# A change to a kernel

A Trainium2 kernel in raw Bass. Each change is traced through the code before it is run; then its result is given, and at the end why.

## The inputs

From the reference program:

~~~python
kernel_name = 'mk_xattn_ffn_d1_seqx_r8_46d296'
~~~

The reference program's inputs, by name, type and shape:

~~~text
x: float32 [4, 256, 128]
ctx_1024: float32 [4, 1601, 128]
L0_xattn_Wq: float32 [128, 128]
L0_xattn_bq: float32 [128]
L0_xattn_Wk: float32 [128, 128]
L0_xattn_bk: float32 [128]
L0_xattn_Wv: float32 [128, 128]
L0_xattn_bv: float32 [128]
L0_ffn_router_weight: float32 [8, 128]
L0_ffn_router_bias: float32 [8]
L0_ffn_gate_up_proj: float32 [8, 128, 512]
L0_ffn_gate_up_bias: float32 [8, 512]
L0_ffn_down_proj: float32 [8, 256, 128]
L0_ffn_down_bias: float32 [8, 128]
~~~

## The kernel

This version passes the check below. Parts that the changes do not touch are left out, as marked.

~~~python
import numpy as np
import concourse.bass as bass
from concourse import mybir
from contextlib import ExitStack
F32 = mybir.dt.float32
F32R = mybir.dt.float32r
ALU = mybir.AluOpType
ACT = mybir.ActivationFunctionType
AX = mybir.AxisListType
BATCHES, QUERIES, DIM = 4, 256, 128
KEYS = 1601
EXPERTS, HIDDEN, TOP_K = 8, 256, 2
P = 128
TILES = BATCHES * QUERIES // P
TPB = QUERIES // P
KT_FULL = KEYS // P
KT = KT_FULL + 1
K_REST = KEYS - KT_FULL * P
KEYS_EVEN = KEYS + KEYS % 2
# ... lines 20 to 25 left out
SCORE_CHUNKS = [(c * _CW, _CW, _CW) for c in range(3)] + [(3 * _CW, KEYS - 3 * _CW, KEYS_EVEN - 3 * _CW)]
NCH = len(SCORE_CHUNKS)
PREP = [(0, 2), (2, 3), (5, 3)]
CTX_GROUPS = [(t, min(4, KT - t)) for t in range(0, KT, 4)]
PT_GROUPS = [(t, min(2, KT - t)) for t in range(0, KT, 2)]
PAIRS = EXPERTS // 2
HALF = TILES // 2
HTOK = HALF * P
STEPS = 2 * EXPERTS
# ... lines 35 to 53 stand in the diff
            return es.enter_context(nc.sbuf_tensor(name, shape, dt))
        def sem(name):
# ... lines 56 to 71 stand in the diff
        ident = sb("ident", [P, P])
        before = sb("before", [P, EXPERTS, EXPERTS])
        minus_half = sb("minus_half", [P, TILES])
        e_base = sb("e_base", [P, HALF * EXPERTS])
# ... lines 76 to 81 left out
        mv2 = sb("mv2", [P, TILES, 2])
        ve2 = sb("ve2", [P, TILES])
        rstd2 = sb("rstd2", [P, TILES])
        xn2 = sb("xn2", [P, TILES, DIM])
        xT = sb("xT", [P, TILES * P])
        qT = sb("qT", [P, TILES * P])
# ... lines 88 to 99 left out
        oT = sb("oT", [P, TPB * P])
        xb = sb("xb", [P, TILES, DIM])
        x1 = sb("x1", [P, TILES, DIM])
        x2_hi = sb("x2_hi", [P, TILES * P], F32R)
        x2_lo = sb("x2_lo", [P, TILES * P], F32R)
        wr_hi = sb("wr_hi", [P, EXPERTS], F32R)
        wr_lo = sb("wr_lo", [P, EXPERTS], F32R)
        logit = sb("logit", [P, TILES, EXPERTS])
        lmax = sb("lmax", [P, TILES])
        ex = sb("ex", [P, TILES, EXPERTS])
# ... lines 110 to 115 left out
        w_scaled = sb("w_scaled", [P, TILES * EXPERTS])
# ... lines 117 to 121 left out
        act_t = [old[:].rearrange("p (c t) -> p c t", c=2) for old in (xT, qT)]
        y_sb = xn2[:].rearrange("p (k t) d -> p k (t d)", k=2)
        out_sb = xn
        S = [es.enter_context(nc.psum_tensor(f"S{i}", [P, 512], F32)) for i in range(4)]
        T = [es.enter_context(nc.psum_tensor(f"T{i}", [P, 512], F32)) for i in range(2)]
# ... lines 127 to 135 stand in the diff
        var2_ready, rstd2_ready, xn2_ready = sem("var2_ready"), sem("rstd2_ready"), sem("xn2_ready")
        xT_done, xT_copied, q_done, q_copied = sem("xT_done"), sem("xT_copied"), sem("q_done"), sem("q_copied")
        g_done, g_hi_ready, g_lo_ready, clip_ready = sem("g_done"), sem("g_hi_ready"), sem("g_lo_ready"), sem("clip_ready")
        t_done, t_free = [sem("t_done0"), sem("t_done1")], [sem("t_free0"), sem("t_free1")]
        ct_hi_ready = sem("ct_hi_ready")
        s_done, s_free = sem("s_done"), sem("s_free")
        negmax_ready, clipped, p_ready = sem("negmax_ready"), sem("clipped"), sem("p_ready")
        o_done, oT_copied, v_done, x1_ready = sem("o_done"), sem("oT_copied"), sem("v_done"), sem("x1_ready")
        xb_ready, inv_ready = sem("xb_ready"), sem("inv_ready")
        x2_done, x2_hi_ready, x2_lo_ready = sem("x2_done"), sem("x2_hi_ready"), sem("x2_lo_ready")
        r_done, logit_ready, ldiff_ready, exp_ready = sem("r_done"), sem("logit_ready"), sem("ldiff_ready"), sem("exp_ready")
        route_ready = sem("route_ready")
        chain = sem("chain")
        w_ready = sem("w_ready")
        w_hi_ready = sem("w_hi_ready")
        gub1_ready = sem("gub1_ready")
# ... lines 152 to 157 stand in the diff
        out_v = out.rearrange("b (t p) d -> p (b t) d", p=P)
        SETUP_CONSTS = 6
# ... lines 160 to 177 stand in the diff
            nc.gpsimd.memset(minus_half[:], -0.5).then_inc(const_ready, 1)
            pool.wait_ge(const_ready, 2)
            nc.gpsimd.affine_select(out=ident[:], in_=ident[:], compare_op=ALU.not_equal, fill=1.0, base=0,
                                    pattern=[[-1, P]], channel_multiplier=1).then_inc(const_ready, 1)
            def inverse_root(dst, src, n, ready, k, then):
                pool.wait_ge(ready, k)
                nc.gpsimd.tensor_tensor(dst, src, minus_half[:, 0:n], ALU.pow).then_inc(then, 1)
            inverse_root(rstd[:, 0:TPB], ve[:, 0:TPB], TPB, var_ready, 1, rstd_ready)
            inverse_root(rstd[:, TPB:TILES], ve[:, TPB:TILES], TILES - TPB, var_ready, 2, rstd_ready)
            nc.gpsimd.memset(e_base[:], E_BASE).then_inc(const_ready, 1)
            nc.gpsimd.memset(before[:], 1.0).then_inc(const_ready, 1)
# ... lines 189 to 196 stand in the diff
                inverse_root(rstd2[:, s], ve2[:, s], TPB, var2_ready, b + 1, rstd2_ready)
            pool.wait_ge(ldiff_ready, 2)
            nc.gpsimd.tensor_tensor(ex[:, HALF:TILES, :], e_base[:].rearrange("p (t e) -> p t e", e=EXPERTS),
                                    logit[:, HALF:TILES, :], ALU.pow).then_inc(exp_ready, 1)
            def add_expert(step, k):
                _, h = PAIR_STEPS[k]
                pool.wait_ge(y_scaled, step + 1)
                acc = x1[:, h * HALF:(h + 1) * HALF, :].rearrange("p t d -> p (t d)")
                if not isinstance(step, int) or step >= 1:
                    pool.wait_ge(y_added, step)
# ... lines 207 to 226 stand in the diff
                t0, n = PREP[j]
                act.wait_ge(q_done, j + 1)
                act.wait_ge(bq_scaled, 1)
                nc.scalar.activation(qT[:, t0 * P:(t0 + n) * P], M[:, 0:n * P], ACT.Identity, bias=bqs_sb[:],
                                     scale=SCALE).then_inc(q_copied, 1)
            def copy_xT(j):
                t0, n = PREP[j]
                act.wait_ge(xT_done, j + 1)
                nc.scalar.activation(xT[:, t0 * P:(t0 + n) * P], M[:, 0:n * P], ACT.Copy).then_inc(xT_copied, 1)
            def split_g(j):
                t0, n = PREP[j]
                act.wait_ge(g_done, j + 1)
                nc.scalar.activation(g_hi[:, t0 * P:(t0 + n) * P], M[:, 0:n * P], ACT.Copy).then_inc(g_hi_ready, 1)
            def split_ctx(b, g):
                t0, n = CTX_GROUPS[g]
                bank, before_it = T_USE["ctx", b, g]
# ... lines 243 to 251 left out
            def copy_pT(b, g):
                t0, n = PT_GROUPS[g]
                bank, before_it = T_USE["pt", b, g]
                rows = P if t0 < KT_FULL else K_REST
                act.wait_ge(t_done[bank], before_it + 1)
                nc.scalar.activation(pT[0:rows, t0:t0 + n, :].rearrange("p t q -> p (t q)"), T[bank][0:rows, 0:n * TPB * P],
                                     ACT.Copy).then_inc(t_free[bank], 1)
            def copy_oT(b):
                act.wait_ge(o_done, b + 1)
                nc.scalar.activation(oT[:], O[:, 0:TPB * P], ACT.Copy).then_inc(oT_copied, 1)
            def split_x2(b):
                act.wait_ge(x2_done, b + 1)
                nc.scalar.activation(x2_hi[:, b * QUERIES:(b + 1) * QUERIES], M[:, 0:QUERIES], ACT.Copy).then_inc(x2_hi_ready, 1)
            copy_xT(0)
            split_ctx(0, 0)
            split_ctx(0, 1)
            evict_q(0)
            split_ctx(0, 2)
# ... lines 270 to 281 stand in the diff
                    split_ctx(b + 1, 2)
# ... lines 283 to 309 stand in the diff
                    if not isinstance(step, int) or step >= 2:
                        act.wait_ge(act_ready, step * 2 - 2)
                    nc.scalar.activation(up[:, k % 2, ih, :], S[2 * ih + 1][:], ACT.Identity,
                                         bias=gub1_sb[:, bass.ds(col + 2 + ih, 1)]).then_inc(up_copied, 1)
                    act.wait_ge(gate_copied, step * 2 + ih + 1)
                    nc.scalar.activation(gate[:, k % 2, ih, :], gate[:, k % 2, ih, :], ACT.Silu,
                                         scale=ALPHA).then_inc(silu_ready, 1)
            def scale_y(step, k, e):
                _, h = PAIR_STEPS[k]
                act.wait_ge(y_done, step + 1)
                if not isinstance(step, int) or step >= 2:
                    act.wait_ge(y_added, step - 1)
                for t in range(HALF):
                    n = h * HALF + t
# ... lines 324 to 331 stand in the diff
                e, h = PAIR_STEPS[k]
                act.wait_ge(route_ready, h + 1)
                scale_y(k, k, e)
                s = k + 2
                expert(s, s % 4, (s // 4 * 2 + PAIR_STEPS[s % 4][0]) * 4)
            with act.Fori(1, PAIRS - 1) as i:
                for k in range(4):
                    scale_y(i * 4 + k, k, i * 2 + PAIR_STEPS[k][0])
                    s = k + 2
# ... lines 341 to 347 stand in the diff
                if k == 0:
                    for h, bank in enumerate((O, M)):
                        act.wait_ge(wT_done, h + 1)
                        nc.scalar.activation(wT[:, h * HTOK:(h + 1) * HTOK], bank[0:EXPERTS, :], ACT.Copy).then_inc(wT_copied, 1)
        @block.vector
        def _(dve):
            links = [0]
            def link(ins):
                links[0] += 1
                ins.then_inc(chain, 1)
                dve.wait_ge(chain, links[0])
            def moments(src, st, m, v, t0, n, then):
                for t in range(t0, t0 + n):
                    ins = nc.vector.bn_stats(st[:, t, :], src[:, t, :])
# ... lines 362 to 366 left out
            def normalise(dst, src, m, r, t0, n, ready, k, then):
                dve.wait_ge(ready, k)
                for t in range(t0, t0 + n):
                    ins = nc.vector.tensor_scalar(dst[:, t, :], src[:, t, :], m[:, t, 0:1], r[:, t:t + 1],
                                                  ALU.subtract, ALU.mult)
                ins.then_inc(then, 1)
            def split_g(j):
                t0, n = PREP[j]
                s = slice(t0 * P, (t0 + n) * P)
                dve.wait_ge(g_hi_ready, j + 1)
                nc.vector.tensor_tensor(g_lo[:, s], M[:, 0:n * P], g_hi[:, s].bitcast(F32), ALU.subtract)
                nc.vector.tensor_scalar(clip_hi[:, t0:t0 + n], M[:, 3 * P:3 * P + n], -1.0, CLIP, ALU.mult, ALU.add)
                nc.vector.tensor_scalar(row_max[:, t0:t0 + n, NCH], M[:, 3 * P:3 * P + n], -1.0, -CLIP,
                                        ALU.mult, ALU.add).then_inc(g_lo_ready, 1)
            def split_ctx(b, g):
                t0, n = CTX_GROUPS[g]
                bank, _ = T_USE["ctx", b, g]
                w = min(n * P, KEYS - t0 * P)
                s = slice(t0 * P, t0 * P + w)
# ... lines 386 to 392 stand in the diff
                    if b >= 1:
                        dve.wait_ge(p_ready, n - TPB + 1)
                for c in chunks:
                    c0, w, _ = SCORE_CHUNKS[c]
                    dve.wait_ge(s_done, n * NCH + c + 1)
# ... lines 398 to 403 stand in the diff
                                            ALU.max).then_inc(clipped, 1)
            def residual(b):
                s = slice(b * TPB, (b + 1) * TPB)
                dve.wait_ge(p_ready, (b + 1) * TPB)
                link(nc.vector.reciprocal(inv_sum[:, s], row_sum[:, s]))
                dve.wait_ge(v_done, b + 1)
                dve.wait_ge(xb_ready, 1)
                for q in range(TPB):
                    n = b * TPB + q
# ... lines 413 to 418 stand in the diff
                s = slice(b * QUERIES, (b + 1) * QUERIES)
                dve.wait_ge(x2_hi_ready, b + 1)
                nc.vector.tensor_tensor(x2_lo[:, s], M[:, 0:QUERIES], x2_hi[:, s].bitcast(F32),
                                        ALU.subtract).then_inc(x2_lo_ready, 1)
# ... lines 423 to 431 stand in the diff
                dve.wait_ge(logit_ready, (h + 1) * HALF // TPB)
                link(nc.vector.tensor_reduce(lmax[:, s], logit[:, s, :], AX.X, ALU.max))
                nc.vector.tensor_tensor(logit[:, s, :], logit[:, s, :], lmax[:, s].unsqueeze(2).to_broadcast(over),
                                        ALU.subtract).then_inc(ldiff_ready, 1)
            def route(h):
                s = slice(h * HALF, (h + 1) * HALF)
                dve.wait_ge(exp_ready, h + 1)
# ... lines 439 to 455 left out
            def split_w(e, buf):
# ... lines 457 to 459 left out
                nc.vector.tensor_tensor(w_lo[buf][:], src, w_hi[buf][:].bitcast(F32), ALU.subtract).then_inc(w_ready, 1)
            def prep_of(n):
                return next(j for j, (t0, m) in enumerate(PREP) if t0 <= n < t0 + m)
            for i in range(2):
                nc.vector.memset(ct_hi[i][:, KEYS:KEYS_EVEN].bitcast(F32), 0.0)
                ins = nc.vector.memset(ct_lo[i][:, KEYS:KEYS_EVEN].bitcast(F32), 0.0)
            nc.vector.memset(inv_sum[:, 0:1], 0.0).then_inc(pad_ready, 1)
# ... lines 467 to 473 stand in the diff
            split_ctx(0, 0)
            split_ctx(0, 1)
            normalise(xn, x_sb, mv, rstd, *PREP[1], rstd_ready, 2, xn_ready)
            split_ctx(0, 2)
# ... lines 478 to 519 stand in the diff
                    nc.vector.tensor_scalar(gate[:, k % 2, ih, :], S[2 * ih][:], gub_sb[:, bass.ds(col + ih, 1)], LIMIT,
                                            ALU.add, ALU.min).then_inc(gate_copied, 1)
                    dve.wait_ge(up_copied, step * 2 + ih + 1)
                    nc.vector.tensor_scalar(up[:, k % 2, ih, :], up[:, k % 2, ih, :], 1.0 + LIMIT, 1.0 - LIMIT,
                                            ALU.min, ALU.max).then_inc(up_clipped, 1)
                if split is not None:
                    dve.wait_ge(gu_done, step * 4 + 4)
                    split_w(split, k % 2)
                for ih in range(2):
                    dve.wait_ge(up_clipped, step * 2 + ih + 1)
                    dve.wait_ge(silu_ready, step * 2 + ih + 1)
                    if not isinstance(step, int) or step >= 2:
# ... lines 532 to 538 stand in the diff
            add_router_bias(last)
            route_differences(1)
            expert(2, 2, 0, split=2)
            route(1)
            expert(3, 3, 4, split=3)
            with dve.Fori(1, PAIRS - 1) as i:
                for k in range(4):
                    e, h = PAIR_STEPS[k]
                    expert(i * 4 + k, k, i * 8 + e * 4, split=i * 2 + 2 + e if h == 1 else None)
            i = PAIRS - 1
            for k in range(4):
# ... lines 550 to 559 stand in the diff
                nc.tensor.matmul(dst, a_hi, b_hi, start=True, stop=False)
                nc.tensor.matmul(dst, a_hi, b_lo, start=False, stop=False)
                return nc.tensor.matmul(dst, a_lo, b_hi, start=False, stop=True)
            def transpose_xn(j):
# ... lines 564 to 569 left out
                for t in range(n):
                    ins = nc.tensor.transpose(M[:, t * P:(t + 1) * P], xn[:, t0 + t, :], ident[:])
# ... lines 572 to 584 stand in the diff
                ins.then_inc(g_done, 1)
            def transpose_ctx(b, g):
                t0, n = CTX_GROUPS[g]
                bank, before_it = T_USE["ctx", b, g]
                pe.wait_ge(ctx_in_s[b], 32)
                if before_it:
                    pe.wait_ge(t_free[bank], before_it)
                for t in range(t0, t0 + n):
                    rows = P if t < KT_FULL else K_REST
                    ins = nc.tensor.transpose(T[bank][:, (t - t0) * P:(t - t0) * P + rows], ctx_sb[b][0:rows, t, :],
                                              ident[0:rows, 0:rows])
                ins.then_inc(t_done[bank], 1)
            def scores(b, q, chunks):
# ... lines 598 to 612 left out
            def transpose_p(b, g):
                t0, n = PT_GROUPS[g]
                bank, before_it = T_USE["pt", b, g]
                pe.wait_ge(p_ready, (b + 1) * TPB)
                pe.wait_ge(t_free[bank], before_it)
                for t in range(t0, t0 + n):
                    rows = P if t < KT_FULL else K_REST
                    for q in range(TPB):
                        at = ((t - t0) * TPB + q) * P
                        ins = nc.tensor.transpose(T[bank][0:rows, at:at + P], pr[:, b % 2, q, t * P:t * P + rows], ident[:])
                ins.then_inc(t_done[bank], 1)
            def weighted_sum(b, g):
                t0, n = PT_GROUPS[g]
                bank, before_it = T_USE["pt", b, g]
                pe.wait_ge(t_free[bank], before_it + 1)
                if g == 0 and b:
                    pe.wait_ge(x1_ready, b)
                for t in range(t0, t0 + n):
                    rows = P if t < KT_FULL else K_REST
                    ins = nc.tensor.matmul(O[:, 0:TPB * P], ctx_sb[b][0:rows, t, :], pT[0:rows, t, :],
                                           start=(t == 0), stop=(t == KT - 1))
# ... lines 634 to 643 stand in the diff
                if b:
                    pe.wait_ge(logit_ready, b)
                for q in range(TPB):
                    ins = nc.tensor.transpose(M[:, q * P:(q + 1) * P], xn2[:, b * TPB + q, :], ident[:])
                ins.then_inc(x2_done, 1)
            def router(b):
                pe.wait_ge(x2_lo_ready, b + 1)
                for q in range(TPB):
                    tok = slice((b * TPB + q) * P, (b * TPB + q + 1) * P)
                    ins = three(M[:, q * EXPERTS:(q + 1) * EXPERTS], x2_hi[:, tok], x2_lo[:, tok], wr_hi[:], wr_lo[:])
                ins.then_inc(r_done, 1)
            transpose_xn(0)
            transpose_ctx(0, 0)
            transpose_ctx(0, 1)
            project_q(0)
# ... lines 659 to 706 stand in the diff
                buf = k % 2
                if ih == 0:
                    pe.wait_ge(w_ready, loads)
                for part in range(2):
                    if isinstance(step, int) and step == 0:
                        if ih == 0 and part == 0:
                            pe.wait_ge(s_free, TILES * NCH)
                    else:
# ... lines 715 to 721 stand in the diff
                    pe.wait_ge(y_scaled, step - 1)
                for t in range(HALF):
                    for ih in range(2):
                        if t == 0:
# ... lines 726 to 742 stand in the diff
            with pe.Fori(1, PAIRS - 1) as i:
                for k in range(4):
                    down(i * 4 + k, k, i * 2 + PAIR_STEPS[k][0])
                    s = k + 2
                    for ih in range(2):
# ... lines 748 to 754 stand in the diff
                        gate_up(i * 4 + s, s, ih, i * 2 + PAIR_STEPS[s][0] + 1)
                if k == 0:
                    pe.wait_ge(logit_ready, BATCHES)
                    pe.wait_ge(route_ready, 2)
                    for h, bank in enumerate((O, M)):
                        for t in range(HALF):
# ... lines 761 to 767 stand in the diff
                            n = h * HALF + t
                            ins = nc.tensor.matmul(bank[:, t * DIM:(t + 1) * DIM], wT[:, n * P:(n + 1) * P], db_sb[:],
                                                   start=True, stop=True)
                        ins.then_inc(db_done, 1)
def kernel(x, ctx_1024, L0_xattn_Wq, L0_xattn_bq, L0_xattn_Wk, L0_xattn_bk, L0_xattn_Wv, L0_xattn_bv,
           L0_ffn_router_weight, L0_ffn_router_bias, L0_ffn_gate_up_proj, L0_ffn_gate_up_bias,
           L0_ffn_down_proj, L0_ffn_down_bias):
    import concourse.bacc as bacc
# ... lines 776 to 788 stand in the diff
    out = nc.dram_tensor("out_x", (BATCHES, QUERIES, DIM), F32, kind="ExternalOutput").ap()
    build(nc, *args, out)
    r = run_bass_kernel_spmd(nc, [arrays], core_ids=[0])
    return r.results[0]["out_x"]
~~~

## The check

Each version is built for the chip and then run in the instruction-level simulator with its race detector on. The run must end, and the outputs must be finite and agree with the reference within bounds. A version can fail by a data race, a semaphore race, a deadlock, NaN or inf, wrong values, a read of memory that it has not written, or a refusal by the build. The simulator fills memory that was never written with NaN and refuses most reads of bytes that still belong to an earlier tile. The race detector takes semaphore waits and drains, with what follows from them, as order. Queue order serves between TensorE's matmuls and transposes, except in the row-tile case below; on another engine it does not order a compute instruction's write after an earlier compute instruction's read, whatever the distance. It also counts as data races, when nothing orders them, two engines on one PSUM bank and 32-partition quadrant, reads included; two matmuls from different row tiles of one tiling mode into one bank and quadrant; and two Pool instructions in which different Q7 cores both read or both write the same 16 partitions, the cores being counted from each operand's start partition. A wait on an engine's compute instruction covers its earlier compute instructions. Most reads of SBUF or PSUM bytes last written under another tensor's name are refused, padding included.

## Change 1, to the kernel above

~~~diff
--- before.py
+++ after.py
@@ -35,19 +35,17 @@
 PAIR_STEPS = [(0, 0), (1, 0), (0, 1), (1, 1)]
 def _transpose_bank_uses():
     order = [("ctx", 0, g) for g in range(len(CTX_GROUPS))]
-    for b in range(BATCHES):
-        if b + 1 < BATCHES:
-            order += [("ctx", b + 1, g) for g in range(len(CTX_GROUPS))]
-        if b >= 1:
-            order += [("pt", b - 1, g) for g in range(len(PT_GROUPS))]
-    order += [("pt", BATCHES - 1, g) for g in range(len(PT_GROUPS))]
+    for b in range(BATCHES + 1):
+        for ctx_part, pt_part in (((0, 1), (0, 1, 2, 3)), ((2, 3), (4, 5, 6))):
+            order += [("ctx", b + 1, g) for g in ctx_part if b + 1 < BATCHES]
+            order += [("pt", b - 1, g) for g in pt_part if b >= 1]
     seen, found = [0, 0], {}
     for kind, b, g in order:
         found[kind, b, g] = (g % 2, seen[g % 2])
         seen[g % 2] += 1
     return found, seen
 T_USE, T_TOTAL = _transpose_bank_uses()
-def build(nc, x, ctx_in, wq, wkT, bqk, wv, bv, wrT, rb, gu, gub, dn, db, out):
+def build(nc, x, ctx_in, att_w, more_w, rows, gu, dn, db, out):
     es = ExitStack()
     with es:
         def sb(name, shape, dt=F32):
@@ -56,16 +54,14 @@
             return es.enter_context(nc.semaphore(name))
         x_sb = sb("x_sb", [P, TILES, DIM])
         ctx_sb = [sb(f"ctx_sb{b}", [P, KT, DIM]) for b in range(BATCHES)]
-        wq_sb = sb("wq_sb", [P, DIM])
-        wkT_sb = sb("wkT_sb", [P, DIM])
-        bqk_sb = sb("bqk_sb", [P, 2])
-        wv_sb = sb("wv_sb", [P, DIM])
+        att_sb = sb("att_sb", [P, 2 * DIM + 2])
+        wq_sb, wkT_sb, bqk_sb = att_sb[:, 0:DIM], att_sb[:, DIM:2 * DIM], att_sb[:, 2 * DIM:2 * DIM + 2]
+        more_sb = sb("more_sb", [P, DIM + EXPERTS + EXPERTS * 4])
+        wv_sb, wr_sb, gub_sb = more_sb[:, 0:DIM], more_sb[:, DIM:DIM + EXPERTS], more_sb[:, DIM + EXPERTS:]
+        rows_sb = sb("rows_sb", [P, DIM + EXPERTS])
+        bv_sb, rb_sb = rows_sb[:, 0:DIM], rows_sb[:, DIM:DIM + EXPERTS]
         bqs_sb = sb("bqs_sb", [P, 1])
-        bv_sb = sb("bv_sb", [P, DIM])
-        wr_sb = sb("wr_sb", [P, EXPERTS])
-        rb_sb = sb("rb_sb", [P, EXPERTS])
         gu_sb = sb("gu_sb", [P, EXPERTS * 2 * HIDDEN])
-        gub_sb = sb("gub_sb", [P, EXPERTS * 4])
         gub1_sb = sb("gub1_sb", [P, EXPERTS * 4])
         dn_sb = sb("dn_sb", [P, EXPERTS * 2 * DIM])
         db_sb = sb("db_sb", [EXPERTS, DIM])
@@ -127,9 +123,9 @@
         O = es.enter_context(nc.psum_tensor("O", [P, 512], F32))
         M = es.enter_context(nc.psum_tensor("M", [P, 512], F32))
         bq_scaled = sem("bq_scaled")
-        x0_in, x1_in, qk_in, route_in = sem("x0_in"), sem("x1_in"), sem("qk_in"), sem("route_in")
+        x0_in, x1_in, att_in, more_in = sem("x0_in"), sem("x1_in"), sem("att_in"), sem("more_in")
         ctx_in_s = [sem(f"ctx_in{b}") for b in range(BATCHES)]
-        v_in, gu_in, dn_in, out_done = sem("v_in"), sem("gu_in"), sem("dn_in"), sem("out_done")
+        rows_in, db_in, gu_in, dn_in, out_done = sem("rows_in"), sem("db_in"), sem("gu_in"), sem("dn_in"), sem("out_done")
         const_ready = sem("const_ready")
         pad_ready = sem("pad_ready")
         var_ready, rstd_ready, xn_ready = sem("var_ready"), sem("rstd_ready"), sem("xn_ready")
@@ -152,6 +148,7 @@
         gu_done, gate_copied, up_copied = sem("gu_done"), sem("gate_copied"), sem("up_copied")
         silu_ready, up_clipped, act_ready = sem("silu_ready"), sem("up_clipped"), sem("act_ready")
         y_done, y_scaled, y_added = sem("y_done"), sem("y_scaled"), sem("y_added")
+        bias_added, y_tile_done = sem("bias_added"), sem("y_tile_done")
         wT_done, wT_copied, db_done, out_ready = sem("wT_done"), sem("wT_copied"), sem("db_done"), sem("out_ready")
         block = es.enter_context(nc.Block())
         x_v = x.rearrange("b (t p) d -> p (b t) d", p=P)
@@ -160,18 +157,24 @@
         @block.sync
         def _(sp):
             sp.dma_start(x_sb[:, 0:TPB], x_v[:, 0:TPB]).then_inc(x0_in, 16)
-            sp.dma_start(x_sb[:, TPB:TILES], x_v[:, TPB:TILES]).then_inc(x1_in, 16)
             for b in range(BATCHES):
                 sp.dma_start(ctx_sb[b][:, 0:KT_FULL, :],
                              ctx_in[b, 0:KT_FULL * P, :].rearrange("(p t) d -> p t d", t=KT_FULL)).then_inc(ctx_in_s[b], 16)
                 sp.dma_start(ctx_sb[b][0:K_REST, KT_FULL, :], ctx_in[b, KT_FULL * P:KEYS, :]).then_inc(ctx_in_s[b], 16)
+                if b == 0:
+                    sp.dma_start(x_sb[:, TPB:TILES], x_v[:, TPB:TILES]).then_inc(x1_in, 16)
+                    sp.dma_start(rows_sb[:], rows.partition_broadcast(P)).then_inc(rows_in, 16)
+                    sp.dma_start(more_sb[:], more_w).then_inc(more_in, 16)
             sp.dma_start(gu_sb[:].rearrange("p (e n) -> p e n", e=EXPERTS), gu.rearrange("e h n -> h e n")).then_inc(gu_in, 16)
             sp.dma_start(dn_sb[:].rearrange("p (e c h) -> p e c h", e=EXPERTS, c=2),
                          dn.rearrange("e (c p) h -> p e c h", p=P)).then_inc(dn_in, 16)
-            for h in range(2):
-                sp.wait_ge(out_ready, h + 1)
-                sp.dma_start(out_v[:, h * HALF:(h + 1) * HALF], out_sb[:, h * HALF:(h + 1) * HALF]).then_inc(out_done, 16)
-            sp.wait_ge(out_done, 32)
+            sp.dma_start(db_sb[:], db).then_inc(db_in, 16)
+            sp.wait_ge(out_ready, 1)
+            sp.dma_start(out_v[:, 0:HALF], out_sb[:, 0:HALF]).then_inc(out_done, 16)
+            for t in range(HALF, TILES, 2):
+                sp.wait_ge(out_ready, t - HALF + 3)
+                sp.dma_start(out_v[:, t:t + 2], out_sb[:, t:t + 2]).then_inc(out_done, 16)
+            sp.wait_ge(out_done, 48)
         @block.gpsimd
         def _(pool):
             nc.gpsimd.memset(ident[:], 0.0).then_inc(const_ready, 1)
@@ -189,8 +192,8 @@
             pool.wait_ge(const_ready, 5)
             nc.gpsimd.affine_select(out=before[:], in_=before[:], compare_op=ALU.is_gt, fill=0.0, base=0,
                                     pattern=[[1, EXPERTS], [-1, EXPERTS]], channel_multiplier=0).then_inc(const_ready, 1)
-            pool.wait_ge(v_in, 32)
-            nc.gpsimd.tensor_tensor(xb[:], x_sb[:], bv_sb[:].unsqueeze(1).to_broadcast([P, TILES, DIM]),
+            pool.wait_ge(rows_in, 16)
+            nc.gpsimd.tensor_tensor(xb[:], x_sb[:], bv_sb.unsqueeze(1).to_broadcast([P, TILES, DIM]),
                                     ALU.add).then_inc(xb_ready, 1)
             for b in range(BATCHES):
                 s = slice(b * TPB, (b + 1) * TPB)
@@ -207,20 +210,14 @@
                 nc.gpsimd.tensor_tensor(acc, acc, y_sb[:, k % 2, :], ALU.add).then_inc(y_added, 1)
             for k in range(4):
                 add_expert(k, k)
-            with pool.Fori(1, PAIRS) as i:
+            with pool.Fori(1, PAIRS - 1) as i:
                 for k in range(4):
                     add_expert(i * 4 + k, k)
+            for k in range(3):
+                add_expert((PAIRS - 1) * 4 + k, k)
         @block.scalar
         def _(act):
-            act.dma_start(wq_sb[:], wq).then_inc(qk_in, 16)
-            act.dma_start(wkT_sb[:], wkT).then_inc(qk_in, 16)
-            act.dma_start(bqk_sb[:], bqk).then_inc(qk_in, 16)
-            act.dma_start(wv_sb[:], wv).then_inc(v_in, 16)
-            act.dma_start(bv_sb[:], bv.partition_broadcast(P)).then_inc(v_in, 16)
-            act.dma_start(wr_sb[:], wrT).then_inc(route_in, 16)
-            act.dma_start(rb_sb[:], rb.partition_broadcast(P)).then_inc(route_in, 16)
-            act.dma_start(gub_sb[:], gub).then_inc(route_in, 16)
-            act.dma_start(db_sb[:], db).then_inc(route_in, 16)
+            act.dma_start(att_sb[:], att_w).then_inc(att_in, 16)
             act.wait_ge(pad_ready, 1)
             nc.scalar.activation(neg_max[:, 0:1], inv_sum[:, 0:1], ACT.Exp)
             def evict_q(j):
@@ -270,12 +267,17 @@
             split_ctx(0, 3)
             split_g(0)
             for b in range(BATCHES):
-                if b + 1 < len(PREP):
-                    copy_xT(b + 1)
                 if b + 1 < BATCHES:
                     split_ctx(b + 1, 0)
                     split_ctx(b + 1, 1)
+                if b + 1 < len(PREP):
+                    copy_xT(b + 1)
+                if b >= 1:
+                    for g in range(3):
+                        copy_pT(b - 1, g)
                 exponentials(b, 0)
+                if b >= 1:
+                    copy_pT(b - 1, 3)
                 if b + 1 < len(PREP):
                     evict_q(b + 1)
                 if b + 1 < BATCHES:
@@ -283,27 +285,17 @@
                     split_ctx(b + 1, 3)
                 if b + 1 < len(PREP):
                     split_g(b + 1)
+                if b >= 2:
+                    split_x2(b - 2)
                 if b >= 1:
-                    copy_pT(b - 1, 0)
-                    copy_pT(b - 1, 1)
+                    for g in range(4, len(PT_GROUPS)):
+                        copy_pT(b - 1, g)
                 exponentials(b, 1)
                 if b >= 1:
-                    copy_pT(b - 1, 2)
-                    copy_pT(b - 1, 3)
-                    if b >= 2:
-                        split_x2(b - 2)
-                    for g in range(4, len(PT_GROUPS)):
-                        copy_pT(b - 1, g)
                     copy_oT(b - 1)
             last = BATCHES - 1
-            for g in range(len(PT_GROUPS)):
-                copy_pT(last, g)
-                if g == 2:
-                    act.wait_ge(ldiff_ready, 1)
-                    nc.scalar.activation(ex[:, 0:HALF, :], logit[:, 0:HALF, :], ACT.Exp).then_inc(exp_ready, 1)
-                if g == 5:
-                    split_x2(last - 1)
-            copy_oT(last)
+            act.wait_ge(ldiff_ready, 1)
+            nc.scalar.activation(ex[:, 0:HALF, :], logit[:, 0:HALF, :], ACT.Exp).then_inc(exp_ready, 1)
             def expert(step, k, col):
                 for ih in range(2):
                     act.wait_ge(gu_done, step * 4 + 2 * ih + 2)
@@ -324,8 +316,14 @@
                     ins = nc.scalar.activation(y_sb[:, k % 2, t * DIM:(t + 1) * DIM], T[k % 2][:, t * DIM:(t + 1) * DIM],
                                                ACT.Copy, scale=w_scaled[:, bass.ds(e * TILES + n, 1)])
                 ins.then_inc(y_scaled, 1)
+            for g in range(3):
+                copy_pT(last, g)
             act.wait_ge(gub1_ready, 1)
             expert(0, 0, 0)
+            for g in range(3, len(PT_GROUPS)):
+                copy_pT(last, g)
+            split_x2(last - 1)
+            copy_oT(last)
             split_x2(last)
             expert(1, 1, 4)
             for k in range(4):
@@ -341,7 +339,8 @@
                     expert(i * 4 + s, s % 4, i * 8 + (s // 4 * 2 + PAIR_STEPS[s % 4][0]) * 4)
             i = PAIRS - 1
             for k in range(4):
-                scale_y(i * 4 + k, k, i * 2 + PAIR_STEPS[k][0])
+                if k < 3:
+                    scale_y(i * 4 + k, k, i * 2 + PAIR_STEPS[k][0])
                 s = k + 2
                 if s < 4:
                     expert(i * 4 + s, s, (i * 2 + PAIR_STEPS[s][0]) * 4)
@@ -386,7 +385,7 @@
                 dve.wait_ge(ct_hi_ready, b * len(CTX_GROUPS) + g + 1)
                 nc.vector.tensor_tensor(ct_lo[b % 2][:, s], T[bank][:, 0:w], ct_hi[b % 2][:, s].bitcast(F32),
                                         ALU.subtract).then_inc(t_free[bank], 1)
-            def clip_scores(b, q, chunks):
+            def clip_scores(b, q, chunks, between):
                 n = b * TPB + q
                 if chunks[0] == 0:
                     dve.wait_ge(g_lo_ready, prep_of(n) + 1)
@@ -398,6 +397,7 @@
                     nc.vector.tensor_scalar(sc[:, q, c0:c0 + w], S[c][:, 0:w], clip_hi[:, n:n + 1], None, ALU.min, ALU.max,
                                             accum_out=row_max[:, n, c:c + 1]).then_inc(s_free, 1)
                 if chunks[-1] == NCH - 1:
+                    between()
                     dve.wait_ge(s_free, (n + 1) * NCH)
                     nc.vector.tensor_reduce(neg_max[:, n:n + 1], row_max[:, n, :], AX.X, ALU.max, negate=True).then_inc(negmax_ready, 1)
                     nc.vector.tensor_scalar(sc[:, q, 0:KEYS], sc[:, q, 0:KEYS], row_max[:, n, NCH:NCH + 1], None,
@@ -413,6 +413,7 @@
                     ins = nc.vector.scalar_tensor_tensor(x1[:, n, :], O[:, q * DIM:(q + 1) * DIM], inv_sum[:, n:n + 1],
                                                          xb[:, n, :], ALU.mult, ALU.add)
                 ins.then_inc(x1_ready, 1)
+            def residual_moments(b):
                 dve.wait_ge(x1_ready, b + 1)
                 moments(x1, stats2, mv2, ve2, b * TPB, TPB, var2_ready)
             def split_x2(b):
@@ -423,9 +424,9 @@
             def add_router_bias(b):
                 s = slice(b * TPB, (b + 1) * TPB)
                 dve.wait_ge(r_done, b + 1)
-                dve.wait_ge(route_in, 64)
+                dve.wait_ge(rows_in, 16)
                 nc.vector.tensor_tensor(logit[:, s, :], M[:, 0:TPB * EXPERTS].rearrange("p (t e) -> p t e", e=EXPERTS),
-                                        rb_sb[:].unsqueeze(1).to_broadcast([P, TPB, EXPERTS]), ALU.add).then_inc(logit_ready, 1)
+                                        rb_sb.unsqueeze(1).to_broadcast([P, TPB, EXPERTS]), ALU.add).then_inc(logit_ready, 1)
             over = [P, HALF, EXPERTS]
             def route_differences(h):
                 s = slice(h * HALF, (h + 1) * HALF)
@@ -467,7 +468,7 @@
             dve.wait_ge(x0_in, 16)
             moments(x_sb, stats, mv, ve, 0, TPB, var_ready)
             normalise(xn, x_sb, mv, rstd, 0, TPB, rstd_ready, 1, xn_ready)
-            dve.wait_ge(qk_in, 48)
+            dve.wait_ge(att_in, 16)
             nc.vector.tensor_scalar(bqs_sb[:], bqk_sb[:, 0:1], SCALE, None, ALU.mult).then_inc(bq_scaled, 1)
             dve.wait_ge(x1_in, 16)
             moments(x_sb, stats, mv, ve, TPB, TILES - TPB, var_ready)
@@ -478,42 +479,41 @@
             split_ctx(0, 3)
             split_g(0)
             for b in range(BATCHES):
-                clip_scores(b, 0, range(NCH))
                 if b + 1 < BATCHES:
                     split_ctx(b + 1, 0)
                     split_ctx(b + 1, 1)
+                def after_first():
+                    if b >= 2:
+                        residual(b - 2)
+                def after_second():
+                    if b + 1 < len(PREP):
+                        split_g(b + 1)
+                    if b >= 2:
+                        split_x2(b - 2)
+                clip_scores(b, 0, range(NCH), after_first)
                 if b >= 2:
-                    residual(b - 2)
-                clip_scores(b, 1, range(NCH))
-                if b >= 2:
-                    normalise(xn2, x1, mv2, rstd2, (b - 2) * TPB, TPB, rstd2_ready, b - 1, xn2_ready)
+                    residual_moments(b - 2)
                 if b + 1 < BATCHES:
                     split_ctx(b + 1, 2)
                     split_ctx(b + 1, 3)
-                if b + 1 < len(PREP):
-                    split_g(b + 1)
+                if b >= 2:
+                    normalise(xn2, x1, mv2, rstd2, (b - 2) * TPB, TPB, rstd2_ready, b - 1, xn2_ready)
+                clip_scores(b, 1, range(NCH), after_second)
                 if b == 0:
                     normalise(xn, x_sb, mv, rstd, *PREP[2], rstd_ready, 2, xn_ready)
-                    dve.wait_ge(route_in, 64)
-                    nc.vector.tensor_scalar(gub1_sb[:], gub_sb[:], 1.0, None, ALU.add).then_inc(gub1_ready, 1)
-                    link(nc.vector.tensor_copy(wr_hi[:], wr_sb[:]))
-                    nc.vector.tensor_tensor(wr_lo[:], wr_sb[:], wr_hi[:].bitcast(F32), ALU.subtract)
+                    dve.wait_ge(more_in, 16)
+                    nc.vector.tensor_scalar(gub1_sb[:], gub_sb, 1.0, None, ALU.add).then_inc(gub1_ready, 1)
+                    link(nc.vector.tensor_copy(wr_hi[:], wr_sb))
+                    nc.vector.tensor_tensor(wr_lo[:], wr_sb, wr_hi[:].bitcast(F32), ALU.subtract)
                 if b == 1:
                     dve.wait_ge(gu_in, 16)
                     split_w(0, 0)
                     split_w(1, 1)
                 if b >= 2:
-                    split_x2(b - 2)
                     add_router_bias(b - 2)
                 if b == BATCHES - 1:
                     route_differences(0)
             last = BATCHES - 1
-            residual(last - 1)
-            normalise(xn2, x1, mv2, rstd2, (last - 1) * TPB, TPB, rstd2_ready, last, xn2_ready)
-            split_x2(last - 1)
-            add_router_bias(last - 1)
-            route(0)
-            residual(last)
             def expert(step, k, col, split=None):
                 for ih in range(2):
                     dve.wait_ge(gu_done, step * 4 + 2 * ih + 1)
@@ -532,7 +532,15 @@
                         dve.wait_ge(y_done, step - 1)
                     nc.vector.tensor_tensor(act_t[k % 2][:, ih, :], up[:, k % 2, ih, :], gate[:, k % 2, ih, :],
                                             ALU.mult).then_inc(act_ready, 1)
+            residual(last - 1)
+            residual_moments(last - 1)
             expert(0, 0, 0)
+            normalise(xn2, x1, mv2, rstd2, (last - 1) * TPB, TPB, rstd2_ready, last, xn2_ready)
+            route(0)
+            split_x2(last - 1)
+            add_router_bias(last - 1)
+            residual(last)
+            residual_moments(last)
             normalise(xn2, x1, mv2, rstd2, last * TPB, TPB, rstd2_ready, BATCHES, xn2_ready)
             split_x2(last)
             expert(1, 1, 4)
@@ -550,10 +558,18 @@
                 expert(i * 4 + k, k, i * 8 + PAIR_STEPS[k][0] * 4)
             for h, bank in enumerate((O, M)):
                 dve.wait_ge(db_done, h + 1)
-                dve.wait_ge(y_added, STEPS - 2 + 2 * h)
+                dve.wait_ge(y_added, STEPS - 2 + h)
                 s = slice(h * HALF, (h + 1) * HALF)
-                nc.vector.tensor_tensor(out_sb[:, s, :], bank[:].rearrange("p (t d) -> p t d", d=DIM), x1[:, s, :],
-                                        ALU.add).then_inc(out_ready, 1)
+                dst = out_sb if h == 0 else x1
+                nc.vector.tensor_tensor(dst[:, s, :], bank[:].rearrange("p (t d) -> p t d", d=DIM), x1[:, s, :],
+                                        ALU.add).then_inc(out_ready if h == 0 else bias_added, 1)
+            dve.wait_ge(bias_added, 1)
+            for t in range(HALF):
+                n = HALF + t
+                dve.wait_ge(y_tile_done, t + 1)
+                w = (EXPERTS - 1) * TILES + n
+                nc.vector.scalar_tensor_tensor(out_sb[:, n, :], T[1][:, t * DIM:(t + 1) * DIM], w_scaled[:, w:w + 1],
+                                               x1[:, n, :], ALU.mult, ALU.add).then_inc(out_ready, 1)
         @block.tensor
         def _(pe):
             def three(dst, a_hi, a_lo, b_hi, b_lo):
@@ -572,13 +588,13 @@
                 ins.then_inc(xT_done, 1)
             def project_q(j):
                 t0, n = PREP[j]
-                pe.wait_ge(qk_in, 48)
+                pe.wait_ge(att_in, 16)
                 pe.wait_ge(xT_copied, j + 1)
-                nc.tensor.matmul(M[:, 0:n * P], wq_sb[:], xT[:, t0 * P:(t0 + n) * P], start=True, stop=True).then_inc(q_done, 1)
+                nc.tensor.matmul(M[:, 0:n * P], wq_sb, xT[:, t0 * P:(t0 + n) * P], start=True, stop=True).then_inc(q_done, 1)
             def fold_keys(j):
                 t0, n = PREP[j]
                 pe.wait_ge(q_copied, j + 1)
-                nc.tensor.matmul(M[:, 0:n * P], wkT_sb[:], qT[:, t0 * P:(t0 + n) * P], start=True, stop=True)
+                nc.tensor.matmul(M[:, 0:n * P], wkT_sb, qT[:, t0 * P:(t0 + n) * P], start=True, stop=True)
                 for t in range(n):
                     ins = nc.tensor.matmul(M[:, 3 * P + t:3 * P + t + 1], qT[:, (t0 + t) * P:(t0 + t + 1) * P],
                                            bqk_sb[:, 1:2], start=True, stop=True)
@@ -634,10 +650,10 @@
                 if t == KT - 1:
                     ins.then_inc(o_done, 1)
             def project_v(b):
-                pe.wait_ge(v_in, 32)
+                pe.wait_ge(more_in, 16)
                 pe.wait_ge(oT_copied, b + 1)
                 for q in range(TPB):
-                    ins = nc.tensor.matmul(O[:, q * DIM:(q + 1) * DIM], oT[:, q * P:(q + 1) * P], wv_sb[:], start=True, stop=True)
+                    ins = nc.tensor.matmul(O[:, q * DIM:(q + 1) * DIM], oT[:, q * P:(q + 1) * P], wv_sb, start=True, stop=True)
                 ins.then_inc(v_done, 1)
             def transpose_x2(b):
                 pe.wait_ge(xn2_ready, b + 1)
@@ -659,48 +675,43 @@
             transpose_ctx(0, 2)
             transpose_ctx(0, 3)
             fold_keys(0)
+            def sum_part(b, part):
+                if part == 0:
+                    transpose_p(b, 0)
+                    transpose_p(b, 1)
+                for g in range(3) if part == 0 else range(3, len(PT_GROUPS)):
+                    if part == 1 and g + 1 < len(PT_GROUPS):
+                        transpose_p(b, g + 1)
+                    weighted_sum(b, g)
+                    if part == 0 and g < 2:
+                        transpose_p(b, g + 2)
             for b in range(BATCHES):
+                if b + 1 < BATCHES:
+                    transpose_ctx(b + 1, 0)
+                    transpose_ctx(b + 1, 1)
                 scores(b, 0, range(0, 2))
                 if b >= 2:
                     project_v(b - 2)
                 scores(b, 0, range(2, NCH))
                 if b + 1 < len(PREP):
                     transpose_xn(b + 1)
-                if b + 1 < BATCHES:
-                    transpose_ctx(b + 1, 0)
-                    transpose_ctx(b + 1, 1)
-                scores(b, 1, range(0, 2))
+                if b >= 1:
+                    sum_part(b - 1, 0)
                 if b + 1 < len(PREP):
                     project_q(b + 1)
-                scores(b, 1, range(2, NCH))
                 if b + 1 < BATCHES:
                     transpose_ctx(b + 1, 2)
                     transpose_ctx(b + 1, 3)
+                scores(b, 1, range(NCH))
                 if b + 1 < len(PREP):
                     fold_keys(b + 1)
+                if b >= 2:
+                    transpose_x2(b - 2)
                 if b >= 1:
-                    transpose_p(b - 1, 0)
-                    transpose_p(b - 1, 1)
-                    for g in range(len(PT_GROUPS)):
-                        weighted_sum(b - 1, g)
-                        if g + 2 < len(PT_GROUPS):
-                            transpose_p(b - 1, g + 2)
-                        if b >= 2 and g == 1:
-                            transpose_x2(b - 2)
-                        if b >= 2 and g == 4:
-                            router(b - 2)
+                    sum_part(b - 1, 1)
+                if b >= 2:
+                    router(b - 2)
             last = BATCHES - 1
-            project_v(last - 1)
-            transpose_p(last, 0)
-            transpose_p(last, 1)
-            for g in range(len(PT_GROUPS)):
-                weighted_sum(last, g)
-                if g + 2 < len(PT_GROUPS):
-                    transpose_p(last, g + 2)
-                if g == 3:
-                    transpose_x2(last - 1)
-                if g == 5:
-                    router(last - 1)
             def gate_up(step, k, ih, loads):
                 _, h = PAIR_STEPS[k]
                 tok = slice(h * HTOK, (h + 1) * HTOK)
@@ -715,7 +726,7 @@
                         pe.wait_ge(up_copied if part else gate_copied, step * 2 + ih - 1)
                     col = slice((part * 2 + ih) * P, (part * 2 + ih + 1) * P)
                     three(S[2 * ih + part][:], w_hi[buf][:, col], w_lo[buf][:, col], x2_hi[:, tok], x2_lo[:, tok]).then_inc(gu_done, 1)
-            def down(step, k, e):
+            def down(step, k, e, tiles_apart=False):
                 if isinstance(step, int) and step < 2:
                     pe.wait_ge(t_free[k % 2], T_TOTAL[k % 2])
                 else:
@@ -726,17 +737,26 @@
                             pe.wait_ge(act_ready, step * 2 + ih + 1)
                         ins = nc.tensor.matmul(T[k % 2][:, t * DIM:(t + 1) * DIM], act_t[k % 2][:, ih, t * P:(t + 1) * P],
                                                dn_sb[:, bass.ds((e * 2 + ih) * DIM, DIM)], start=(ih == 0), stop=(ih == 1))
-                ins.then_inc(y_done, 1)
+                    if tiles_apart:
+                        ins.then_inc(y_tile_done, 1)
+                if not tiles_apart:
+                    ins.then_inc(y_done, 1)
             gate_up(0, 0, 0, 1)
+            gate_up(0, 0, 1, 1)
+            project_v(last - 1)
+            sum_part(last, 0)
+            sum_part(last, 1)
+            transpose_x2(last - 1)
+            gate_up(1, 1, 0, 2)
             project_v(last)
-            gate_up(0, 0, 1, 1)
-            gate_up(1, 1, 0, 2)
+            router(last - 1)
             gate_up(1, 1, 1, 2)
-            transpose_x2(last)
-            router(last)
             pe.wait_ge(dn_in, 16)
             for k in range(4):
                 down(k, k, PAIR_STEPS[k][0])
+                if k == 0:
+                    transpose_x2(last)
+                    router(last)
                 s = k + 2
                 for ih in range(2):
                     gate_up(s, s % 4, ih, s // 4 * 2 + PAIR_STEPS[s % 4][0] + 1)
@@ -748,7 +768,7 @@
                         gate_up(i * 4 + s, s % 4, ih, i * 2 + s // 4 * 2 + PAIR_STEPS[s % 4][0] + 1)
             i = PAIRS - 1
             for k in range(4):
-                down(i * 4 + k, k, i * 2 + PAIR_STEPS[k][0])
+                down(i * 4 + k, k, i * 2 + PAIR_STEPS[k][0], tiles_apart=(k == 3))
                 s = k + 2
                 if s < 4:
                     for ih in range(2):
@@ -761,7 +781,7 @@
                             ins = nc.tensor.transpose(bank[0:EXPERTS, t * P:(t + 1) * P], w_route[:, h * HALF + t, :], ident[:])
                         ins.then_inc(wT_done, 1)
                 if k == 1:
-                    pe.wait_ge(route_in, 64)
+                    pe.wait_ge(db_in, 16)
                     for h, bank in enumerate((O, M)):
                         pe.wait_ge(wT_copied, h + 1)
                         for t in range(HALF):
@@ -776,13 +796,13 @@
     from concourse.bass_utils import run_bass_kernel_spmd
     a = np.ascontiguousarray
     arrays = {
-        "in_x": a(x), "in_ctx": a(ctx_1024), "in_wq": a(L0_xattn_Wq), "in_wkT": a(np.asarray(L0_xattn_Wk).T),
-        "in_bqk": a(np.stack([np.asarray(L0_xattn_bq), np.asarray(L0_xattn_bk)], axis=1)),
-        "in_wv": a(L0_xattn_Wv), "in_bv": a(L0_xattn_bv),
-        "in_wrT": a(np.asarray(L0_ffn_router_weight).T), "in_rb": a(L0_ffn_router_bias),
-        "in_gu": a(L0_ffn_gate_up_proj),
-        "in_gub": a(np.asarray(L0_ffn_gate_up_bias).reshape(EXPERTS * 4, P).T),
-        "in_dn": a(L0_ffn_down_proj), "in_db": a(L0_ffn_down_bias),
+        "in_x": a(x), "in_ctx": a(ctx_1024),
+        "in_att_w": a(np.concatenate([L0_xattn_Wq, np.asarray(L0_xattn_Wk).T, np.asarray(L0_xattn_bq)[:, None],
+                                      np.asarray(L0_xattn_bk)[:, None]], axis=1)),
+        "in_more_w": a(np.concatenate([L0_xattn_Wv, np.asarray(L0_ffn_router_weight).T,
+                                       np.asarray(L0_ffn_gate_up_bias).reshape(EXPERTS * 4, P).T], axis=1)),
+        "in_rows": a(np.concatenate([L0_xattn_bv, L0_ffn_router_bias])),
+        "in_gu": a(L0_ffn_gate_up_proj), "in_dn": a(L0_ffn_down_proj), "in_db": a(L0_ffn_down_bias),
     }
     nc = bacc.Bacc("TRN2", target_bir_lowering=False, num_devices=1)
     args = [nc.dram_tensor(n, v.shape, mybir.dt.from_np(v.dtype), kind="ExternalInput").ap() for n, v in arrays.items()]
~~~

### Trace

1. Hunks in order.
- `T_USE` order is now ctx 0,1, pt 0–3, ctx 2,3, pt 4–6 per trip; `build` takes packed inputs.
- `att_sb` [128,258], `more_sb` [128,168] and `rows_sb` [128,136] replace single tiles; the old names become slices.
- New semaphores: `att_in`, `more_in`, `rows_in`, `db_in`, `bias_added`, `y_tile_done`.
- SP: loads are reordered; three stores; `out_done` 48.
- Pool: `xb` waits `rows_in`; `add_expert` runs steps 0–14.
- ACT: one DMA; loop and tail reordered; `scale_y` of step 15 removed.
- DVE: `between()` in `clip_scores`; `residual_moments` split off; loop and tail reordered; new ending reads `T[1]` per tile.
- PE: new waits; `sum_part`; loop and tail reordered; `down(..., tiles_apart)`; `db_in`.
- Host: arrays are concatenated.

2. Packed loads. The widths are 128+128+1+1 = 258, 128+8+32 = 168 and 128+8 = 136, matching the tiles. Each load has its own semaphore, waited at 16. `project_q` and the `bqs_sb` scale wait `att_in`; `fold_keys` follows `project_q` on PE. `project_v` and the DVE block at b = 0 wait `more_in`, which precedes every DVE read of `gub_sb`. Pool and `add_router_bias` wait `rows_in`; the `db_sb` matmuls wait `db_in`. Pool's read of `x_sb` tiles 2–7 follows `var_ready` 2, which follows `x1_in`. Every slice is written under its tile's name before the first read.

3. T bank order. KT = 13 gives 4 ctx groups and 7 pt groups. PE on a middle trip issues ctx 0, 1; then part 0: tp0, tp1, ws0, tp2, ws1, tp3, ws2; ctx 2, 3; then part 1: tp4, ws3, tp5, ws4, tp6, ws5, ws6. The transposes match `order`. Each use waits `t_free[bank] >= before_it`, so the ACT and DVE increments of `t_free` form one chain. Trip 0 has no pt uses and trip 3 no ctx uses, in both the list and the code. The tail supplies pt(3, 0–6), so `T_TOTAL` is reached.

4. Does the loop deadlock? Trip b = 2.
- PE ctx(3,0), (3,1) need the copies pt(0,6), pt(0,5), which ACT did on trip 1.
- `project_v(0)` needs `oT_copied` 1, from the end of ACT's trip 1.
- tp0 needs DVE `split_ctx(3,0)`, first in DVE's trip.
- ws0 waits `x1_ready` 1. `residual(0)` runs in `after_first` and needs `s_done` and `v_done` 1, both issued earlier on PE.
- ACT `copy_pT(1,0..2)`, `exponentials(2,0)`, `copy_pT(1,3)` release ctx(3,2) and (3,3).
- DVE `split_ctx` 2, 3 and `normalise` give `xn2_ready` 1 for `transpose_x2(0)`.
- ACT `split_x2(0)` precedes copies 4–6 and feeds `after_second`.
On trips 0 and 1, `copy_xT`, `evict_q` and `split_g` each follow their PE producer. Tile 5 waits `g_lo_ready` 3, given on trip 1. The bodies of `scores`, `exponentials` and the waits of `transpose_xn` are left out. The printed waits close no cycle.

5. Buffers in the loop. Is `ct_lo` complete before `scores(1,0)`? PE first issues ctx(2,0), (2,1), whose `t_free` waits are met by DVE's `split_ctx(1,2)` and `(1,3)`, so it is. `ct_hi[(b+1)%2]` is overwritten after `t_done` of a transpose that follows `scores(b-1,1)` on PE. `split_g(b+1)` inside `clip_scores(b,1)` writes `row_max` rows 2–4 at n = 1 and rows 5–7 at n = 3, disjoint from the row being reduced. `transpose_x2(0)` writes M after `xn2_ready` 1, a DVE instruction later than `split_g(2)`. `transpose_x2(1)` waits `logit_ready` 1. O is rewritten by ws0 only after `x1_ready`.

6. Tail liveness. `gate_up(0,…)` waits `s_free` 32 and reads tokens 0–511, covered by `x2_lo_ready` 2 in `router(1)`. `residual(2)` opens DVE's tail and releases ws(3,0). ACT `expert(0)` needs `gate_copied`, which DVE gives right after `residual_moments(2)`; copies 3–6 follow. Next come `transpose_x2(2)` with `xn2_ready` 3, `project_v(3)` with `oT_copied` 4 and `router(2)` with `x2_lo_ready` 3, each produced without a later PE instruction. `down(0)` needs `act_ready` 1 and 2. `transpose_x2(3)` waits `xn2_ready` 4 and `logit_ready` 3. ACT `split_x2(3)` then frees `expert(1)`, which releases `gate_up(2)`. The chain completes.

7. `y_sb` aliases `xn2`: k = 0 is tiles 0–3 and k = 1 is tiles 4–7. `down(0)` now precedes `transpose_x2(3)`, which reads tiles 6 and 7. Can `scale_y` overwrite them early? `scale_y(0)` writes tiles 0–3 only. `scale_y(1)` waits `y_done` 2, from `down(1)`, which stands after that transpose on PE. The reorder is safe here.

8. Counts. Pool runs 4 + 8 + 3 = 15 adds. Half 0 is last added at step 13 (`y_added` 14 = `STEPS - 2`), half 1 at step 14 (`y_added` 15). `y_done` ends at 15; the highest waits are 15 (ACT, step 14) and 14 (DVE, step 15). `down(15)` waits `y_scaled` 14, the read of `T[1]` at step 13. `out_ready` ends at 1 + 4 = 5; SP waits 1, 3, 5, and three stores give 48. The weight column is 7·8 + n, expert 7, as step 15 requires. `dve.wait_ge(bias_added, 1)` orders the in-place write of `x1` before its reads.

9. The new ending on `T[1]`. The tensor is `[P, 512]` fp32, 2048 bytes per partition. The Trainium skill, PSUM — Partial Sum Buffer, gives a bank as 2 KiB, so all four tiles share one bank on all four quadrants. `down(15, 3, 7, tiles_apart=True)` writes columns 0–127, 128–255, 256–383 and 384–511, with `ins.then_inc(y_tile_done, 1)` after each tile. DVE runs `dve.wait_ge(y_tile_done, t + 1)` and then reads `T[1][:, t * DIM:(t + 1) * DIM]`. At t = 0 the wait covers the two matmuls of tile 0 only. Is the read ordered against the matmuls of tiles 1–3? DVE's other waits reach PE no later than `db_done` (issued at k = 1) and `y_added` 15, which goes back through `y_scaled` 15 to `down(14)`. PE waits only at t = 0 of `down`, on `y_scaled` and `act_ready`, and never on `out_ready`. Neither direction has an edge. The same page states that a different address in the same bank and quadrant still collides and that PSUM must be guarded by bank, not by address. The removed `scale_y(15)` waited `y_done` 16, after all four tiles. The reads at t = 0, 1, 2 conflict with later writes; only t = 3 is ordered.

10. Weighing. Steps 2–8 close on printed lines: no cycle, no miscount, no unwritten read, and the operands stay on legal engines, with one PSUM input per DVE instruction. Step 9 stands: a VectorE read and TensorE writes in bank `T[1]` with no semaphore between them, missing on every schedule. The run should reach the last expert step, and the detector should report the bank conflict between the read of tile 0 and the matmuls of tile 1.

Verdict before the run: it fails with a data race (chance of passing: 4 in 100).

### Result

The version failed with a data race.

~~~text
PsumBankConflict: PSUM bank conflict (core 0): DVE READ(T1) and the earlier PE WRITE(T1) both use PSUM bank 5, partitions 0-31, and nothing orders them: the earlier instruction is PE instruction #702 and engine DVE is only synchronized with PE instructions through #696.
Prior Instruction I-2419 :  PE Matmult out=[dt.float32@T1_set+384:[[512, 128], [1, 128]]] in=[dt.float32@dn_sb_set+1920:[[2048, 128], [1, 128]], dt.float32@qT_set+896:[[1024, 128], [1, 128]]] start_tensor_calc=False stop_tensor_calc=True tile_size=(128, 128) tile_position=(0, 0)  update:S[y_tile_done]++1
Current Instruction I-1392 : DVE TensorScalarPtr wait:S[y_tile_done]>=1 out=[dt.float32@xn_set+512:[[1024, 128], [1, 128]]] in=[dt.float32@T1_set:[[512, 128], [1, 128]], dt.float32@w_scaled_set+60:[[64, 128], [1, 1]], dt.float32@x1_set+512:[[1024, 128], [1, 128]]] op0=AluOpType.mult reverse0=False op1=AluOpType.add reverse1=False apply_transpose=False is_tensor_scalar_addr=False is_scalar_tensor_tensor=True is_tensor_tensor_scan=False negate_second_output=False  update:S[out_ready]++1
~~~

## Trying a fix

Step 9 found this fault. DVE's read of `T1` at `y_tile_done` >= 1 is synchronized through PE #696, tile 0's second matmul; PE #702, writing `T1` at +384, is tile 3's second matmul, six later in the same bank 5.

~~~diff
--- before.py
+++ after.py
@@ -569,5 +569,5 @@
                 dve.wait_ge(y_tile_done, t + 1)
                 w = (EXPERTS - 1) * TILES + n
-                nc.vector.scalar_tensor_tensor(out_sb[:, n, :], T[1][:, t * DIM:(t + 1) * DIM], w_scaled[:, w:w + 1],
+                nc.vector.scalar_tensor_tensor(out_sb[:, n, :], S[t][:, 0:DIM], w_scaled[:, w:w + 1],
                                                x1[:, n, :], ALU.mult, ALU.add).then_inc(out_ready, 1)
         @block.tensor
@@ -736,5 +736,6 @@
                         if t == 0:
                             pe.wait_ge(act_ready, step * 2 + ih + 1)
-                        ins = nc.tensor.matmul(T[k % 2][:, t * DIM:(t + 1) * DIM], act_t[k % 2][:, ih, t * P:(t + 1) * P],
+                        dst = S[t][:, 0:DIM] if tiles_apart else T[k % 2][:, t * DIM:(t + 1) * DIM]
+                        ins = nc.tensor.matmul(dst, act_t[k % 2][:, ih, t * P:(t + 1) * P],
                                                dn_sb[:, bass.ds((e * 2 + ih) * DIM, DIM)], start=(ih == 0), stop=(ih == 1))
                     if tiles_apart:
~~~

Each last-step tile gets its own bank, so `y_tile_done` >= t + 1 covers every write to the bank read, and later tiles write elsewhere. The new risk is reusing `S`: step 15's first `act_ready` wait, 31, follows DVE's gate reads and its `up_copied` waits, hence ACT's reads of all up banks. No `gate_up` follows. Counts and allocations stay unchanged. Only an ordering fault hidden by this one, or in left-out lines, weighs against it. Chance of passing: 90 in 100.

The patched version passed the check.

The run confirms the separation: the check reports no conflict and no later fault in the simulator; the patched version was not run on a chip. The patch cures the fault and keeps the per-tile reads of the change. One wait is now more than needed: `pe.wait_ge(y_scaled, step - 1)` at step 15 guards `T[1]`, which that step no longer writes. Waiting for `y_tile_done` 4 before the first read would also order the accesses, but gives up their overlap.

## Why change 1 failed

The deciding rule is the Trainium skill's, PSUM — Partial Sum Buffer: two engines on one bank and quadrant collide even at different addresses. In the passing kernel `scale_y` read this bank only after `act.wait_ge(y_done, step + 1)`, behind all four tiles.

A chip could fail too (not run): where the two accesses overlap in time, the same page gives `PSUM_COLLISION`, status 1004, and mostly wrong data for colliding reads.

The trace in hindsight. The verdict before the run was right. Step 9 decided it, with the true cause. Step 10 expected the report against "the matmuls of tile 1"; the message names tile 3's last matmul. Its "Steps 2–8 close on printed lines" was also too strong, since step 4 rests on left-out bodies. Step 9's "never on `out_ready`" and step 8's counts hold on recount. Step 4 rested on the left-out `scores`, `exponentials` and `transpose_xn` waits, and said so; step 5's claims on `ct_hi` and `ct_lo` also need the left-out reads in `scores`, unstated. The patched version passed with only the banks of the last step's tiles changed, in the write and the read, which settles the deadlock and buffer doubts of steps 4 to 7 for the simulator.

To carry over. When one completion signal over a PSUM tensor is split into per-tile signals so a reader can start early, check whether the tiles share a 2 KiB bank and quadrant; if so, and nothing else orders the early read against the later matmuls, they can collide although the columns differ.
